# A change to a kernel

A Trainium2 kernel in raw Bass. Each change is traced through the code before it is run; then its result is given, and at the end why.

## The inputs

From the reference program:

~~~python
kernel_name = 'mk_gps_d1_gnn_r8_39b3cf'
~~~

The reference program's inputs, by name, type and shape:

~~~text
x: float32 [1250, 512]
src: int32 [20000]
dst: int32 [20000]
L0_gnn_W1: float32 [512, 512]
L0_gnn_b1: float32 [512]
L0_gnn_gamma: float32 [512]
L0_gnn_beta: float32 [512]
L0_gnn_W2: float32 [512, 512]
L0_gnn_b2: float32 [512]
L0_mix_Wq: float32 [512, 512]
L0_mix_bq: float32 [512]
L0_mix_Wk: float32 [512, 512]
L0_mix_bk: float32 [512]
L0_mix_Wv: float32 [512, 512]
L0_mix_bv: float32 [512]
L0_mix_Wo: float32 [512, 512]
L0_mix_bo: float32 [512]
L0_ffn_router_w: float32 [64, 512]
L0_ffn_w1: float32 [256, 512]
L0_ffn_b1: float32 [256]
L0_ffn_w2: float32 [512, 256]
L0_ffn_b2: float32 [512]
~~~

## The kernel

This version passes the check below. Parts that the changes do not touch are left out, as marked.

~~~python
from contextlib import ExitStack
import concourse.bass as bass
from concourse import mybir
F32 = mybir.dt.float32
F32R = mybir.dt.float32r
BF16 = mybir.dt.bfloat16
FP16 = mybir.dt.float16
I32 = mybir.dt.int32
U32 = mybir.dt.uint32
ALU = mybir.AluOpType
ACT = mybir.ActivationFunctionType
AX_X = mybir.AxisListType.X
P = 128
# ... lines 14 to 16 left out
        self.eng, self.sem, self.n = eng, sem, 0
# ... lines 18 to 21 left out
def gps_layer(nc, x, src, dst, W1, b1, gamma, beta, W2, b2, WqT, bq, WkT, bk, WvT, bv, WoT, bo,
              rwT, w1T, fb1, w2T, fb2, out):
    T, D = x.shape
    NB = -(-T // P)
    TP = NB * P
    LAST = T - (NB - 1) * P
    KC = D // P
    H = 8
    DH = D // H
    NPAIR = H // 2
    TILES = [(c, min(512, TP - c)) for c in range(0, TP, 512)]
    KTILES = [(c, min(512, T - c)) for c in range(0, T, 512)]
    NT = len(TILES)
    E = src.shape[0]
    EP = max(p for p in range(1, P + 1) if E % p == 0)
    EC = E // EP
    SC = 4 * P
    NSC = -(-E // SC) + NB
    NSC += NSC % 2
    NCH = 4 * NSC
    NE = rwT.shape[1]
# ... lines 43 to 45 left out
    NG = H * NB
# ... lines 47 to 51 left out
    with ExitStack() as ctx:
        def sb(name, shape, dt):
            return ctx.enter_context(nc.sbuf_tensor(name, shape, dt))
        def sem(name):
            return ctx.enter_context(nc.semaphore(name))
        ident = sb("ident", [P, P], F32)
        ones_m = sb("ones_m", [P, P], F32)
        mask_a = sb("mask_a", [P, P], F32)
        mask_b = sb("mask_b", [P, P], F32)
        head_ones = sb("head_ones", [P, P], F32)
        before = sb("before", [P, P], F32)
        iota_f = sb("iota_f", [P, P], F32)
# ... lines 64 to 69 left out
        rowsum = sb("rowsum", [P, NG], F32)
        negr = sb("negr", [P, NG], F32)
        negmax = sb("negmax", [P, 2], F32)
        dinv = sb("dinv", [P, NB], F32)
# ... lines 74 to 82 left out
        bkt_row = sb("bkt_row", [1, NSC], I32)
# ... lines 84 to 87 left out
        def at(name, kib, shape, dt):
            return nc.alloc_sbuf_tensor_at(name, shape, dt, offset=arena_base + int(kib * KIB))
# ... lines 90 to 94 left out
        X = at("X", 128, [P, NB, D], F32)
        QF = [at(f"qf{r}", 128 + 15 * r, [P, TP], F32) for r in range(2)]
# ... lines 97 to 103 left out
        e_dst = at("e_dst", 168.75, [EP, EC], I32)
        e_bkt = at("e_bkt", 169.5, [EP, EC], I32)
        e_bf = at("e_bf", 170.25, [EP, EC], F32)
        e_mask = at("e_mask", 171, [EP, EC], F32)
        e_cum = at("e_cum", 171.75, [EP, EC], F32)
        e_pos = at("e_pos", 172.5, [EP, EC], F32)
        e_tmp = at("e_tmp", 173.25, [EP, EC], I32)
        e_tot = at("e_tot", 174, [P, NB], F32)
        e_base = at("e_base", 174.125, [P, NB], F32)
        e_cnt = at("e_cnt", 174.25, [P, NB], F32)
        e_cnti = at("e_cnti", 174.375, [P, NB], I32)
        e_end = at("e_end", 174.5, [P, NB], F32)
        e_nsc = at("e_nsc", 174.625, [P, NB], F32)
        e_acc = at("e_acc", 174.75, [1, NSC], F32)
        e_fill = at("e_fill", 175, [P, NCH * 2 // 4], I32)
        QS = [at(f"qs{r}", 0 + 20 * r, [P, 2, TP], F32R) for r in range(2)]
        KS = [at(f"ks{r}", 10 + 20 * r, [P, TP], F32R) for r in range(2)]
        VS = [at(f"vs{r}", 15 + 20 * r, [P, NB, P], F32R) for r in range(2)]
        PT = [[at(f"pt{r}{'hl'[k]}", 40 + 20 * r + 10 * k, [P, NB, 2 * P], F32R) for k in range(2)] for r in range(2)]
        SN = [at(f"sn{r}", 80 + 5 * r, [P, T], F32) for r in range(2)]
# ... lines 124 to 147 stand in the diff
        W2_RAW = at("w2_raw", 42, [P, KC, D], F32)
        b2_all = at("b2_all", 50, [P, D], F32)
        ht = at("ht", 52, [P, 2, D], F32)
        H2 = [at("h2_hi", 60, [P, NB, D], F32R), at("h2_lo", 80, [P, NB, D], F32R)]
        row_junk = at("row_junk", 95, [P, TP], F32)
        XN = [at(f"xn{r}", kib, [P, D], F32) for r, kib in enumerate((36, 38, 3, 5))]
        X2T = [at("x2t_hi", 177, [P, KC, TP], F32R), at("x2t_lo", 40, [P, KC, TP], F32R)]
# ... lines 155 to 158 left out
        F2_RAW = at("f2_raw", 15, [P, FC, D], F32)
        F2 = [at("f2_hi", 19, [P, FC, D], F32R), at("f2_lo", 23, [P, FC, D], F32R)]
        fb2_all = at("fb2_all", 27, [P, D], F32)
        LG = at("LG", 100, [P, NB, NE], F32)
        EL = at("EL", 102.5, [P, NB, NE], F32)
# ... lines 164 to 166 left out
        zsum = at("zsum", 34.125, [P, NB], F32)
        l1neg = at("l1neg", 34.25, [P, NB], F32)
# ... lines 169 to 171 left out
        PS = ctx.enter_context(nc.psum_tensor("PS", [P, 8, 512], F32))
        ps_flat = PS[:, :, :].rearrange("p a b -> p (a b)")
        const_done = sem("const_done")
        x_pad = sem("x_pad")
        x_in = [sem(f"x_in{b}") for b in range(NB)]
        bias_in = sem("bias_in")
        edge_in = sem("edge_in")
# ... lines 179 to 187 left out
        etot_ready = sem("etot_ready")
        epre_ready = sem("epre_ready")
        scat_ready = sem("scat_ready")
        scat_done = sem("scat_done")
        edges_back = sem("edges_back")
# ... lines 193 to 202 left out
        h1_done = sem("h1_done")
# ... lines 204 to 207 left out
        ks_ps = sem("ks_ps")
        ks_read = sem("ks_read")
        qk_out = [sem("qk_out0"), sem("qk_out1")]
# ... lines 211 to 213 left out
        p_exp = sem("p_exp")
        p_pad = sem("p_pad")
        pt_ps = sem("pt_ps")
        pt_hi = sem("pt_hi")
        pt_lo = sem("pt_lo")
# ... lines 219 to 225 stand in the diff
        on_hi = sem("on_hi")
        on_lo = sem("on_lo")
        wo_in = sem("wo_in")
        wo_hi = sem("wo_hi")
        wo_lo = sem("wo_lo")
        xr_in = sem("xr_in")
        xr_b = sem("xr_b")
        wo_ps = sem("wo_ps")
        acc_done = sem("acc_done")
        e_ready = sem("e_ready")
# ... lines 236 to 239 left out
        ct_add = sem("ct_add")
# ... lines 241 to 243 left out
        dd_ready = sem("dd_ready")
        dr_ps = sem("dr_ps")
        dr_done = sem("dr_done")
# ... lines 247 to 271 left out
        el_done = sem("el_done")
# ... lines 273 to 283 left out
        def blk(b):
            return slice(b * P, (b + 1) * P)
# ... lines 286 to 288 left out
        def row_bcast(v):
            return v.rearrange("(a n) -> a n", a=1).to_broadcast([P, v.shape[0]])
        def w_view(w):
            return w.rearrange("(c p) n -> p c n", p=P)
        @block.sync
        def _(sp):
# ... lines 295 to 314 left out
            def load_head(h, slot):
# ... lines 316 to 321 left out
                sp.dma_start(VS[slot][:, :, :].bitcast(F32).rearrange("p b d -> p (b d)"),
                             v_dram[:, bass.ds(h, 1), :].rearrange("p a n -> p (a n)")).then_inc(stack_in[slot], 16)
            sp.wait_ge(v_lo, NB)
            sp.dma_start(v_dram, VV[:, :, :, :].bitcast(F32).rearrange("p h b d -> p h (b d)")).then_inc(v_out, 16)
            for j in range(2 * NPAIR):
                sp.wait_ge(qk_lo, NT * (j + 1))
                pr, d = j % NPAIR, (q_dram if j < NPAIR else k_dram)
                sp.dma_start(d[0, blk(pr), :], QH[j % 2][:, :].bitcast(F32)).then_inc(qk_out[j % 2], 16)
                sp.dma_start(d[1, blk(pr), :], QL[j % 2][:, :].bitcast(F32)).then_inc(qk_out[j % 2], 16)
                if j == NPAIR + 1:
                    sp.wait_ge(v_out, 16)
                    sp.wait_ge(qk_out[0], 32 * (NPAIR // 2 + 1))
                    load_head(0, 0)
                    load_head(1, 1)
            sp.wait_ge(qk_out[0], 32 * NPAIR)
            sp.wait_ge(qk_out[1], 32 * NPAIR)
            with sp.Fori(1, NPAIR) as p:
                for s in range(2):
# ... lines 340 to 351 stand in the diff
            sp.wait_ge(acc_done, NB)
            sp.dma_start(W2_RAW[:, :, :], w_view(W2)).then_inc(w2_in, 16)
            sp.dma_start(b2_all[:, :], row_bcast(b2)).then_inc(w2_in, 16)
            sp.wait_ge(h2_ps, NB)
            sp.dma_start(RW_RAW[:, :, :], w_view(rwT)).then_inc(f_in, 16)
            sp.dma_start(F1_RAW[:, :, :], w_view(w1T)).then_inc(f_in, 16)
            sp.dma_start(F2_RAW[:, :, :], w_view(w2T)).then_inc(f_in, 16)
            sp.dma_start(fb2_all[:, :], row_bcast(fb2)).then_inc(f_in, 16)
            for b in range(NB):
                n = P if b < NB - 1 else LAST
                sp.wait_ge(y_done, b + 1)
                sp.dma_start(out[b * P:b * P + n, :], ACC[0:n, b, :]).then_inc(out_done, 16)
            sp.wait_ge(out_done, 16 * NB)
        @block.gpsimd
        def _(gp):
            link = Chain(gp, pool)
            nc.gpsimd.memset(X[:, NB - 1, :], 0.0).then_inc(x_pad, 1)
# ... lines 369 to 377 left out
            link(nc.gpsimd.memset(head_ones[DH:P, DH:P], 1.0))
            nc.gpsimd.memset(ident[:, :], 0.0)
            link(nc.gpsimd.memset(before[:, :], 1.0))
            nc.gpsimd.affine_select(out=ident[:, :], in_=ident[:, :], compare_op=ALU.not_equal, fill=1.0,
                                    base=0, pattern=[[-1, P]], channel_multiplier=1)
            nc.gpsimd.affine_select(out=before[:, :], in_=before[:, :], compare_op=ALU.is_gt, fill=0.0,
                                    base=0, pattern=[[1, P]], channel_multiplier=-1)
            nc.gpsimd.iota(iota_f[:, :], pattern=[[1, P]], base=0, channel_multiplier=0,
                           allow_small_or_imprecise_dtypes=True)
            nc.gpsimd.iota(iota_h[:, :], pattern=[[1, TP]], base=0, channel_multiplier=0,
                           allow_small_or_imprecise_dtypes=True).then_inc(const_done, 1)
            gp.wait_ge(fill_out, 64)
            gp.wait_ge(scat_ready, 1)
            for c in range(EC):
# ... lines 392 to 413 stand in the diff
        def _(act):
            def xt_high(b):
                act.wait_ge(xt_ps, b + 1)
                nc.scalar.activation(XT[0][:, :, bass.ds(b * P, P)],
                                     PS[:, bass.ds(b % 2, 1), :].rearrange("p a (c t) -> p (a c) t", c=KC),
                                     ACT.Copy).then_inc(xt_hi, 1)
            def v_high(b):
                act.wait_ge(v_biased, b + 1)
                nc.scalar.activation(VV[:, :, bass.ds(b, 1), 0:DH].rearrange("p h a d -> p (h a) d"),
                                     vt[:, bass.ds(b % 2, 1), :].rearrange("p a (h d) -> p (a h) d", h=H),
                                     ACT.Copy).then_inc(v_hi, 1)
            xt_high(0)
            xt_high(1)
            for n in range(2):
                act.wait_ge(w_in[n], 16)
                nc.scalar.activation(WH[n][0][:, :, :], WRAW[n][:, :, :], ACT.Copy).then_inc(w_hi, 1)
# ... lines 430 to 434 left out
            for n in range(2):
                act.wait_ge(w_in[n + 2], 16)
                act.wait_ge((v_ps, h1_ps)[n], NB)
                nc.scalar.activation(WH[n][0][:, :, :], WRAW[n][:, :, :], ACT.Copy).then_inc(w_hi, 1)
# ... lines 439 to 441 left out
            for j in range(2 * NPAIR):
                pr = j % NPAIR
                bias = (bq_sb if j < NPAIR else bk_sb)[:, pr:pr + 1]
# ... lines 445 to 448 left out
                for t, (c0, w) in enumerate(TILES):
# ... lines 450 to 452 left out
                    nc.scalar.activation(QH[j % 2][:, c0:c0 + w], PS[:, n % 4, 0:w], ACT.Relu,
                                         bias=bias).then_inc(qk_act, 1)
            def exp_step(p, i):
# ... lines 456 to 459 left out
                nc.scalar.activation(PR[i % 2][:, 0:T], SN[i % 2][:, :], ACT.Exp, scale=-1.0,
                                     bias=negmax[:, i % 2:i % 2 + 1],
                                     accum_out=rowsum[:, bass.ds(g, 1)]).then_inc(p_exp, 1)
# ... lines 463 to 470 left out
            def out_step(p, k):
# ... lines 472 to 476 left out
                nc.scalar.activation(one(OM[keep, bass.ds(p, 1), cols]), PS[move, 6 + k % 2, 0:2 * P],
                                     ACT.Copy).then_inc(o_out, 1)
# ... lines 479 to 493 left out
            for r in range(2):
                act.wait_ge(qk_out[r], 32 * NPAIR)
            att_steps(0)
            with act.Fori(1, NPAIR) as p:
                att_steps(p)
            hi_step(NPAIR - 1, 2 * NB - 1)
            for k in range(NB - 2, NB):
# ... lines 501 to 509 stand in the diff
            def one_hot(i, par, wait=True):
                nc.scalar.activation(oh_dist[par][:, :], iota_h[:, :], ACT.Abs, scale=-1.0,
                                     bias=e_sf[:, bass.ds(i * 4 + 3, 1)]).then_inc(oh_dist_done, 1)
                act.wait_ge(oh_dist_done, i + 1)
                if wait:
                    act.wait_ge(ct_ps, i - 1)
# ... lines 516 to 521 stand in the diff
                one_hot(k * 2, 0)
                one_hot(k * 2 + 1, 1)
            act.wait_ge(ct_add, NB + NSC)
            for b in range(NB // 2):
                if b > 0:
                    act.wait_ge(deg_half, b)
                nc.scalar.activation(row_junk[:, :], CT[:, b, :], ACT.Copy, accum_out=deg[:, b:b + 1]).then_inc(deg_half, 1)
            act.wait_ge(deg_half, NB // 2)
            for b in range(NB):
                if b == NB // 2:
                    act.wait_ge(deg_dve, 1)
# ... lines 533 to 545 stand in the diff
                scale, bias = small[:, c:c + 1], small[:, KC + c:KC + c + 1]
                nc.scalar.activation(GR[0][:, c, :], G[:, c, :], ACT.Relu, scale=scale, bias=bias)
                nc.scalar.activation(G[:, c, :], G[:, c, :], ACT.Relu, scale=scale, bias=bias).then_inc(gr_relu, 1)
            act.wait_ge(g_ps, KC * NT)
            with act.Fori(0, NB) as b:
                act.wait_ge(h2_b, b + 1)
                nc.scalar.activation(one(H2[0][:, bass.ds(b, 1), :]), one(ht[:, bass.ds(b % 2, 1), :]), ACT.Copy,
                                     scale=dinv[:, bass.ds(b, 1)]).then_inc(h2_hi, 1)
            act.wait_ge(f_in, 64)
            for raw, hi in ((RW_RAW, RW[0]), (F1_RAW, F1[0]), (F2_RAW, F2[0])):
                nc.scalar.activation(hi[:, :, :], raw[:, :, :], ACT.Copy).then_inc(f_hi, 1)
            def x2t_high(b):
                act.wait_ge(x2t_ps, b + 1)
                nc.scalar.activation(X2T[0][:, :, blk(b)], PS[:, 2 + b % 2, :].rearrange("p (c t) -> p c t", c=KC),
                                     ACT.Copy).then_inc(x2t_hi, 1)
            def gelu(t, f):
                n, (c0, w) = FC * t + f, TILES[t]
                act.wait_ge(u_ps, n + 1)
                nc.scalar.activation(HF[:, f, c0:c0 + w], PS[:, (6, 7, 0)[n % 3], 0:w], ACT.Gelu,
                                     bias=fb1_sb[:, f:f + 1]).then_inc(u_gelu, 1)
                act.wait_ge(u_gelu, n + 1)
                nc.scalar.activation(HFH[0][:, f, c0:c0 + w], HF[:, f, c0:c0 + w], ACT.Copy).then_inc(u_hi, 1)
            for b in range(8):
                x2t_high(b)
            act.wait_ge(a2_ps, NB)
            gelu(0, 0)
            gelu(0, 1)
            x2t_high(8)
            x2t_high(9)
            for t in (1, 2):
# ... lines 576 to 584 stand in the diff
            link = Chain(ve, dve)
            def rsqrt(out_t, in_t, n):
                t, ti = nt_a[:, 0:n], nt_i[:, 0:n]
                link(V.tensor_scalar(ti, in_t.bitcast(I32), 1, None, ALU.logical_shift_right))
                link(V.tensor_scalar(out_t.bitcast(I32), ti, float(-0x5F3759DF), -1.0, ALU.add, ALU.mult))
                for _ in range(3):
                    link(V.scalar_tensor_tensor(t, out_t, -0.5, out_t, ALU.mult, ALU.mult))
                    link(V.tensor_tensor(t, t, in_t, ALU.mult))
                    link(V.scalar_tensor_tensor(out_t, t, 1.5, out_t, ALU.add, ALU.mult))
            def layernorm(b0, b1, src_of, dst_of, free, arrived, done):
                for b in range(b0, b1):
                    arrived(b)
                    last = V.bn_stats(ln_st[:, b, :], src_of(b))
                link(last)
                for b in range(b0, b1):
                    last = V.bn_aggr(ln_mv[:, b, :], ln_st[:, b, :])
                link(last)
                link(V.tensor_scalar(var_c[:, b0:b1], ln_mv[:, b0:b1, 1], EPS_LN, None, ALU.add))
                rsqrt(rstd[:, b0:b1], var_c[:, b0:b1], b1 - b0)
                for b in range(b0, b1):
# ... lines 605 to 624 stand in the diff
                                ALU.subtract).then_inc(w_lo, 1)
            def xt_low(b):
                ve.wait_ge(xt_hi, b + 1)
                V.tensor_tensor(XT[1][:, :, bass.ds(b * P, P)],
                                PS[:, bass.ds(b % 2, 1), :].rearrange("p a (c t) -> p (a c) t", c=KC),
                                XT[0][:, :, bass.ds(b * P, P)].bitcast(F32), ALU.subtract).then_inc(xt_lo, 1)
            def v_bias(b):
                ve.wait_ge(v_ps, b + 1)
                V.tensor_tensor(one(vt[:, bass.ds(b % 2, 1), :]), one(PS[:, bass.ds(b % 2 + 2, 1), :]), bv_all[:, :],
                                ALU.add).then_inc(v_biased, 1)
            def h1_bias(b):
                ve.wait_ge(h1_ps, b + 1)
                V.tensor_tensor(one(H1[:, bass.ds(b, 1), :]), one(PS[:, bass.ds(b % 2 + 4, 1), :]), b1_all[:, :],
                                ALU.add).then_inc(h1_done, 1)
            def v_low(b):
                ve.wait_ge(v_hi, b + 1)
                V.tensor_tensor(VV[:, :, bass.ds(b, 1), DH:P].rearrange("p h a d -> p (h a) d"),
                                vt[:, bass.ds(b % 2, 1), :].rearrange("p a (h d) -> p (a h) d", h=H),
                                VV[:, :, bass.ds(b, 1), 0:DH].rearrange("p h a d -> p (h a) d").bitcast(F32),
                                ALU.subtract).then_inc(v_lo, 1)
            xt_low(0)
# ... lines 646 to 657 stand in the diff
                h1_bias(b)
                v_low(b)
                xt_low(b + 2)
            ve.wait_ge(v_lo, NB - 3)
            v_bias(NB - 2)
            h1_bias(NB - 2)
# ... lines 664 to 670 left out
            def edge_offsets():
                ve.wait_ge(epre_ready, 1)
# ... lines 673 to 688 left out
            def edge_places():
                link(V.tensor_copy(e_tmp[:, :], e_pos[:, :]))
                link(V.tensor_scalar(pos_i[:, :], e_tmp[:, :], 2, P - 1, ALU.logical_shift_right, ALU.bitwise_and))
                link(V.tensor_scalar(pos_i[:, :], pos_i[:, :], float(NCH), None, ALU.mult))
                link(V.tensor_scalar(e_bkt[:, :], e_tmp[:, :], 9, 2, ALU.logical_shift_right, ALU.logical_shift_left))
                link(V.tensor_tensor(pos_i[:, :], pos_i[:, :], e_bkt[:, :], ALU.add))
                link(V.tensor_scalar(e_tmp[:, :], e_tmp[:, :], 3, None, ALU.bitwise_and))
                link(V.tensor_tensor(pos_i[:, :], pos_i[:, :], e_tmp[:, :], ALU.add))
                link(V.tensor_scalar(pairs[:, :, 0], e_dst[:, :], P - 1, None, ALU.bitwise_and))
                V.tensor_copy(pairs[:, :, 1], e_src[:, :]).then_inc(scat_ready, 1)
            def superchunk_offsets():
                link(V.memset(e_acc[:, :], 0.0))
                for b in range(NB):
# ... lines 702 to 708 stand in the diff
                for t, (c0, w) in enumerate(TILES):
                    n, c = NT * j + t, slice(c0, c0 + w)
                    ve.wait_ge(qk_act, n + 1)
                    V.tensor_tensor(lo[:, c], f[:, c], hi[:, c].bitcast(F32), ALU.subtract).then_inc(qk_lo, 1)
                if j == 0:
                    edge_offsets()
# ... lines 715 to 721 left out
            ve.wait_ge(ks_ps, 1)
# ... lines 723 to 727 left out
            def neg_step(p, i):
# ... lines 729 to 732 left out
                V.tensor_scalar(SN[i % 2][:, :], ps_flat[:, 0:T], negr[:, bass.ds(g, 1)], None, ALU.mult, ALU.min,
                                accum_out=negmax[:, i % 2:i % 2 + 1]).then_inc(s_neg, 1)
            def lo_step(p, i):
                g = p * (2 * NB) + i
                q = slice((i % 2) * P, (i % 2 + 1) * P)
                for part, (b0, b1) in enumerate(PARTS):
                    ve.wait_ge(pt_hi, g * 2 + (part + 1))
                    V.tensor_tensor(PT[i // 2 % 2][1][:, b0:b1, q], pt_banks(b0, b1),
                                    PT[i // 2 % 2][0][:, b0:b1, q].bitcast(F32), ALU.subtract).then_inc(pt_lo, 1)
# ... lines 742 to 748 left out
            ve.wait_ge(ks_ps, 1)
            for s in range(2):
                V.memset(PR[s][:, T:TP], 0.0).then_inc(p_pad, 1)
            att_steps(0)
            with ve.Fori(1, NPAIR) as p:
                att_steps(p)
# ... lines 755 to 793 stand in the diff
                    ve.wait_ge(ct_ps, i - 1)
                for j in range(4):
                    col = bass.ds(i * 4 + j, 1)
                    if j < 3:
                        V.tensor_scalar(OHS[4 * par + j][:, :], iota_h[:, :], e_sf[:, col], None, ALU.is_equal)
                    V.tensor_scalar(OHD[4 * par + j][:, :], iota_h[:, 0:P], e_df[:, col], None,
                                    ALU.is_equal).then_inc(oh_dve, 1)
            def add_counts(i, par):
                off = ve.value_load(bkt_row[0:1, bass.ds(i, 1)], min_val=0, max_val=(NB - 1) * TP)
                ve.wait_ge(ct_ps, i + 1)
                ve.wait_ge(ct_add, i + NB)
                V.tensor_tensor(ct_flat[:, bass.ds(off, T)], ps_flat[:, par * 2048:par * 2048 + T],
                                ct_flat[:, bass.ds(off, T)], ALU.add).then_inc(ct_add, 1)
# ... lines 807 to 833 left out
            def channel_stats(c):
# ... lines 835 to 840 left out
                for t, (c0, w) in enumerate(KTILES):
                    last = V.bn_stats(ln_st[:, t, :], G[:, c, c0:c0 + w])
# ... lines 843 to 897 left out
            def hidden_low(t):
                c0, w = TILES[t]
# ... lines 900 to 925 left out
            for b in range(NB):
                last = V.max(top8[:, b, :], LG[:, b, :])
            link(last)
            for b in range(NB):
                last = V.max_index(idx8[:, b, :], top8[:, b, :], LG[:, b, :])
# ... lines 931 to 950 left out
            ve.wait_ge(el_done, NB)
# ... lines 952 to 955 left out
            for b in range(NB):
                V.scalar_tensor_tensor(ACC[:, b, :], fb2_all[:, :], gate[:, b:b + 1], ACC[:, b, :],
                                       ALU.mult, ALU.add).then_inc(y_b, 1)
            for b in range(NB):
                ve.wait_ge(y_ps, b + 1)
                ve.wait_ge(y_b, b + 1)
                V.scalar_tensor_tensor(ACC[:, b, :], PS[:, 1 + b % 3, :], gate[:, b:b + 1], ACC[:, b, :],
                                       ALU.mult, ALU.add).then_inc(y_done, 1)
        @block.tensor
        def _(pe):
            MM = nc.tensor.matmul
            def product(out_t, pairs_t):
                steps = [(a[i], b[j]) for a, b in pairs_t for i, j in ((0, 0), (0, 1), (1, 0))]
                for s, (l, r) in enumerate(steps):
# ... lines 970 to 978 stand in the diff
                    pe.wait_ge(xt_lo, b - 1)
                for c in range(KC):
                    last = nc.tensor.transpose(PS[:, b % 2, c * P:(c + 1) * P], X[:, b, c * P:(c + 1) * P], ident[:, :])
                last.then_inc(xt_ps, 1)
            transpose_x(0)
            transpose_x(1)
            for b in range(NB):
                pe.wait_ge(xt_lo, b + 1)
                for n, (ready, used) in enumerate(((v_ps, v_biased), (h1_ps, h1_done))):
                    if b == 0:
                        pe.wait_ge(w_lo, n + 1)
                    if b >= 2:
                        pe.wait_ge(used, b - 1)
                    product(PS[:, 2 + 2 * n + b % 2, :], [([XT[l][:, c, blk(b)] for l in range(2)],
                                                           [WH[n][l][:, c, :] for l in range(2)])
# ... lines 994 to 999 stand in the diff
                for b in range(NB):
                    g = 2 * NB * (j - NPAIR) + b
                    last = MM(PS[:, 6, g:g + NB + 1:NB], QF[j % 2][:, blk(b)], head_ones[:, DH - 1:DH + 1],
                              start=True, stop=True)
                if j == 2 * NPAIR - 1:
                    last.then_inc(ks_ps, 1)
                else:
                    last.then_inc(ks_read, 1)
            for j in range(2 * NPAIR):
# ... lines 1009 to 1011 left out
                for t, (c0, w) in enumerate(TILES):
# ... lines 1013 to 1023 left out
            def scores(p, i):
# ... lines 1025 to 1029 left out
                for part in range(2):
                    for t, (c0, w) in enumerate(KTILES):
                        last = MM(PS[:, t, 0:w], QS[s][:, part, blk(i % NB)], KS[s][:, c0:c0 + w],
                                  start=part == 0, stop=part == 1)
                last.then_inc(s_ready, 1)
            def transposes(p, i):
                g = p * (2 * NB) + i
                pe.wait_ge(p_exp, g + 1)
                for part, (b0, b1) in enumerate(PARTS):
                    if not (first(p) and i == 0):
                        pe.wait_ge(pt_lo, g * 2 - (1 - part))
                    for b in range(b0, b1):
                        last = nc.tensor.transpose(PS[:, 3 + b // 4, b % 4 * P:(b % 4 + 1) * P], PR[i % 2][:, blk(b)],
                                                   ident[:, :])
                    last.then_inc(pt_ps, 1)
            def values(p, k, half):
                if half == 0:
                    pe.wait_ge(pt_lo, p * (4 * NB) + 4 * (k + 1))
                    if not (first(p) and k < 2):
                        pe.wait_ge(o_out, p * NB + k - 1)
                for b in range(half * NB // 2, (half + 1) * NB // 2):
                    for part in range(2):
                        last = MM(PS[:, 6 + k % 2, 0:2 * P], VS[k // (NB // 2)][:, b, :], PT[k % 2][part][:, b, :],
                                  start=b == 0 and part == 0, stop=b == NB - 1 and part == 1)
                if half == 1:
                    last.then_inc(av_done, 1)
# ... lines 1056 to 1066 left out
                        values(p - 1, k + NB, half)
            pe.wait_ge(p_pad, 2)
            att_steps(0)
            with pe.Fori(1, NPAIR) as p:
                att_steps(p)
            transposes(NPAIR - 1, 2 * NB - 1)
# ... lines 1073 to 1098 stand in the diff
                for j in range(4):
                    if j < 3:
                        pe.wait_ge(oh_dve, i * 4 + (j + 1))
                    else:
                        pe.wait_ge(oh_dve, i * 4 + 4)
                        pe.wait_ge(oh_act, i + 1)
                    for t, (c0, w) in enumerate(KTILES):
                        last = MM(PS[:, 4 * par + t, 0:w], OHD[4 * par + j][:, :], OHS[4 * par + j][:, c0:c0 + w],
# ... lines 1107 to 1122 stand in the diff
                    last = MM(PS[:, n % 8, 0:w], HS[l][:, b, c * P:(c + 1) * P], CTR[:, b, c0:c0 + w],
                              start=b == 0 and l == 0, stop=b == NB - 1 and l == 1)
                if b == NB - 1:
                    last.then_inc(g_ps, 1)
            for b in range(NB):
                pe.wait_ge(ct_ready, b + 1)
# ... lines 1129 to 1134 stand in the diff
                    pe.wait_ge(g_done, n - 7)
                for b in range(NB):
                    agg1(n, b)
            def h2_part(b, c):
                for k, (i, j) in enumerate(((0, 0), (0, 1), (1, 0))):
                    last = MM(PS[:, (b + 4) % 8, :], GR[i][:, c, blk(b)], W2H[j][:, c, :],
                              start=c == 0 and k == 0, stop=c == KC - 1 and k == 2)
                if c == KC - 1:
                    last.then_inc(h2_ps, 1)
            pe.wait_ge(w2_lo, 1)
            pe.wait_ge(g_done, KC * NT - 3)
# ... lines 1146 to 1149 left out
            pe.wait_ge(g_done, KC * NT)
# ... lines 1151 to 1156 left out
            def agg2(b):
# ... lines 1158 to 1161 left out
                for d in range(NB):
                    if b == 0:
                        pe.wait_ge(h2_lo, d + 1)
                    for l in range(2):
                        last = MM(PS[:, A2_BANKS[b % 4], :], CTR[:, d, blk(b)], H2[l][:, d, :],
                                  start=d == 0 and l == 0, stop=d == NB - 1 and l == 1)
                last.then_inc(a2_ps, 1)
            def transpose_x2(b):
# ... lines 1170 to 1172 left out
                for c in range(KC):
                    last = nc.tensor.transpose(PS[:, 2 + b % 2, c * P:(c + 1) * P], XN[b % 4][:, c * P:(c + 1) * P],
# ... lines 1175 to 1262 left out
~~~

## The check

Each version is built for the chip and then run in the instruction-level simulator with its race detector on. The run must end, and the outputs must be finite and agree with the reference within bounds. A version can fail by a data race, a semaphore race, a deadlock, NaN or inf, wrong values, a read of memory that it has not written, or a refusal by the build. The simulator fills memory that was never written with NaN and refuses most reads of bytes that still belong to an earlier tile. The race detector takes semaphore waits and drains, with what follows from them, as order. Queue order serves between TensorE's matmuls and transposes, except in the row-tile case below; on another engine it does not order a compute instruction's write after an earlier compute instruction's read, whatever the distance. It also counts as data races, when nothing orders them, two engines on one PSUM bank and 32-partition quadrant, reads included; two matmuls from different row tiles of one tiling mode into one bank and quadrant; and two Pool instructions in which different Q7 cores both read or both write the same 16 partitions, the cores being counted from each operand's start partition. A wait on an engine's compute instruction covers its earlier compute instructions. Most reads of SBUF or PSUM bytes last written under another tensor's name are refused, padding included.

## Change 1, to the kernel above

~~~diff
--- before.py
+++ after.py
@@ -124,24 +124,24 @@
         PR = [at(f"pr{r}", 90 + 5 * r, [P, TP], F32) for r in range(2)]
         OP = at("OP", 100, [P, NPAIR, TP], F32)
         OM = at("OM", 120, [P, NPAIR, TP], F32)
-        DG = [at(f"dg{r}", 80 + 5 * r, [P, NB, P], F32) for r in range(2)]
         ON = [at("on_hi", 40, [P, NPAIR, TP], F32R), at("on_lo", 60, [P, NPAIR, TP], F32R)]
         WO = [at("wo_hi", 0, [P, KC, D], F32R), at("wo_lo", 8, [P, KC, D], F32R)]
         WO_RAW = at("wo_raw", 140, [P, KC, D], F32)
-        XR = at("XR", 16, [P, NB, D], F32)
-        bo_all = at("bo_all", 36, [P, D], F32)
+        bo_all = at("bo_all", 148, [P, D], F32)
+        head_rows = at("head_rows", 150, [P, D], F32)
+        sums_t = at("sums_t", 80, [H, TP], F32)
         ACC = at("ACC", 157, [P, NB, D], F32)
         CT = at("CT", 105, [P, NB, TP], F32)
         CTR = at("CTR", 105, [P, NB, TP], F32R)
         OHS = [at(f"ohs{r}", 80 + 2.5 * r, [P, TP], BF16) for r in range(8)]
-        OHD = [at(f"ohd{r}", 100 + 0.25 * r, [P, P], BF16) for r in range(8)]
-        e_load = at("e_load", 102, [P, NCH, 2], I32)
-        e_df = at("e_df", 103.625, [P, NCH], F32)
+        OHD = [at(f"ohd{r}", 28 + 0.25 * r, [P, P], BF16) for r in range(8)]
+        e_load = at("e_load", 24, [P, NCH, 2], I32)
+        e_df = at("e_df", 26, [P, NCH], F32)
         oh_dist = [at(f"oh_dist{r}", 60 + 2.5 * r, [P, TP], BF16) for r in range(2)]
-        e_sf = at("e_sf", 36, [P, NCH], F32)
-        DGD = at("DGD", 16, [P, NB, P], F32)
+        e_sf = at("e_sf", 27, [P, NCH], F32)
         HS = [at("hs_hi", 60, [P, NB, D], F32R), at("hs_lo", 80, [P, NB, D], F32R)]
         G = at("G", 16, [P, KC, TP], F32)
+        roots_t = at("roots_t", 100, [1, TP], F32)
         dinv_all = at("dinv_all", 36, [P, TP], F32)
         GR = [at("gr_hi", 177, [P, KC, TP], F32R), at("gr_lo", 16, [P, KC, TP], F32R)]
         W2H = [at("w2_hi", 0, [P, KC, D], F32R), at("w2_lo", 8, [P, KC, D], F32R)]
@@ -219,7 +219,10 @@
         av_done = sem("av_done")
         o_out = sem("o_out")
         rinv_done = sem("rinv_done")
-        diag_done = sem("diag_done")
+        edges_placed = sem("edges_placed")
+        rt_ps = sem("rt_ps")
+        head_rows_done = sem("head_rows_done")
+        rt_done = sem("rt_done")
         o_sum = sem("o_sum")
         r_ps = sem("r_ps")
         on_f = sem("on_f")
@@ -340,12 +343,6 @@
                     sp.wait_ge(av_done, (p - 1) * NB + (s + 1) * (NB // 2))
                     load_head(p * 2 + s, s)
             sp.wait_ge(av_done, NG // 2)
-            sp.dma_start(WO_RAW[:, :, :], w_view(WoT)).then_inc(wo_in, 16)
-            sp.wait_ge(x_pad, 2)
-            sp.dma_start(XR[:, 0:NB - 1, :], x[0:(NB - 1) * P, :].rearrange("(b p) d -> p b d", p=P)).then_inc(xr_in, 16)
-            sp.dma_start(XR[0:LAST, NB - 1, :], x[(NB - 1) * P:T, :]).then_inc(xr_in, 16)
-            sp.dma_start(bo_all[:, :], row_bcast(bo)).then_inc(xr_in, 16)
-            sp.wait_ge(on_lo, NPAIR * NT)
             sp.wait_ge(scat_done, 16 * EC)
             sp.dma_start(e_load[:, :, :].rearrange("p c t -> p (c t)"),
                          e_dram.rearrange("(p c) t -> p (c t)", p=P)).then_inc(edges_back, 16)
@@ -392,22 +389,37 @@
                 nc.gpsimd.indirect_dma_start(
                     out=e_dram, out_offset=bass.IndirectOffsetOnAxis(ap=pos_i[:, c:c + 1], axis=0),
                     in_=pairs[:, c, :], in_offset=None).then_inc(scat_done, 16)
-            gp.wait_ge(av_done, NG // 2)
-            nc.gpsimd.memset(XR[:, NB - 1, :], 0.0).then_inc(x_pad, 1)
-            gp.wait_ge(rinv_done, 1)
-            for p in range(NPAIR):
-                gp.wait_ge(r_ps, p * NT)
-                for s in range(2):
-                    nc.gpsimd.tensor_tensor(
-                        DG[s][:, :, :], ident[:, None, :].to_broadcast([P, NB, P]),
-                        rowsum[:, p * (2 * NB) + s * NB:p * (2 * NB) + (s + 1) * NB].rearrange("p (a b) -> p a b", b=1).to_broadcast([P, NB, P]),
-                        ALU.mult).then_inc(diag_done, 1)
+            gp.wait_ge(edges_placed, 1)
+            gp.wait_ge(h1_done, NB)
+            gp.wait_ge(ks_ps, 1)
+            gp.wait_ge(qk_out[0], 32 * NPAIR)
+            gp.wait_ge(qk_out[1], 32 * NPAIR)
+            nc.gpsimd.memset(ACC[:, NB - 1, :], 0.0).then_inc(x_pad, 1)
+            gp.wait_ge(x_pad, 2)
+            gp.dma_start(ACC[:, 0:NB - 1, :], x[0:(NB - 1) * P, :].rearrange("(b p) d -> p b d", p=P)).then_inc(xr_in, 16)
+            gp.dma_start(ACC[0:LAST, NB - 1, :], x[(NB - 1) * P:T, :]).then_inc(xr_in, 16)
+            gp.dma_start(bo_all[:, :], row_bcast(bo)).then_inc(xr_in, 16)
+            gp.dma_start(WO_RAW[:, :, :], w_view(WoT)).then_inc(wo_in, 16)
+            link(nc.gpsimd.memset(head_rows[:, :], 1.0))
+            link(nc.gpsimd.affine_select(out=head_rows[:, :], in_=head_rows[:, :], compare_op=ALU.is_ge, fill=0.0,
+                                         base=0, pattern=[[1, D]], channel_multiplier=-DH))
+            nc.gpsimd.affine_select(out=head_rows[:, :], in_=head_rows[:, :], compare_op=ALU.is_ge, fill=0.0,
+                                    base=DH - 1, pattern=[[-1, D]], channel_multiplier=DH).then_inc(head_rows_done, 1)
             gp.wait_ge(xr_in, 48)
-            nc.gpsimd.tensor_tensor(XR[:, :, :], XR[:, :, :], bo_all[:, None, :].to_broadcast([P, NB, D]),
+            nc.gpsimd.tensor_tensor(ACC[:, :, :], ACC[:, :, :], bo_all[:, None, :].to_broadcast([P, NB, D]),
                                     ALU.add).then_inc(xr_b, 1)
-            gp.wait_ge(dd_ready, 1)
-            nc.gpsimd.tensor_tensor(DGD[:, :, :], ident[:, None, :].to_broadcast([P, NB, P]),
-                                    dinv[:, :, None].to_broadcast([P, NB, P]), ALU.mult).then_inc(diag_done, 1)
+            for p in range(NPAIR - 1):
+                gp.wait_ge(o_out, NB * (p + 1))
+                nc.gpsimd.tensor_tensor(OP[:, p, :], OP[:, p, :], OM[:, p, :], ALU.add).then_inc(o_sum, 1)
+            gp.wait_ge(wo_lo, 1)
+            gp.wait_ge(xr_b, 1)
+            nc.gpsimd.memset(CT[:, 7:NB, :], 0.0)
+            gp.wait_ge(o_sum, NPAIR)
+            nc.gpsimd.memset(CT[:, 3:7, :], 0.0)
+            gp.wait_ge(on_lo, NPAIR * NT)
+            link(nc.gpsimd.memset(CT[:, 0:3, :], 0.0))
+            for b in range(NB):
+                nc.gpsimd.tensor_copy(CT[:, b, b * P:(b + 1) * P], ident[:, :]).then_inc(ct_add, 1)
         def one(ap3):
             return ap3.rearrange("p a d -> p (a d)")
         @block.scalar
@@ -501,9 +513,12 @@
                 out_step(NPAIR - 1, k)
             act.wait_ge(wo_in, 16)
             nc.scalar.activation(WO[0][:, :, :], WO_RAW[:, :, :], ACT.Copy).then_inc(wo_hi, 1)
-            for p in range(NPAIR):
-                for t, (c0, w) in enumerate(TILES):
-                    act.wait_ge(on_f, NT * p + t + 1)
+            act.wait_ge(rt_ps, 1)
+            nc.scalar.activation(sums_t[:, :], ps_flat[0:H, 3 * 512:3 * 512 + TP], ACT.Copy).then_inc(rt_done, 1)
+            act.wait_ge(av_done, NG // 2)
+            for t, (c0, w) in enumerate(TILES):
+                for p in range(NPAIR):
+                    act.wait_ge(on_f, NPAIR * t + p + 1)
                     nc.scalar.activation(ON[0][:, p, c0:c0 + w], OP[:, p, c0:c0 + w], ACT.Copy).then_inc(on_hi, 1)
             act.wait_ge(w2_in, 32)
             nc.scalar.activation(W2H[0][:, :, :], W2_RAW[:, :, :], ACT.Copy).then_inc(w2_hi, 1)
@@ -516,6 +531,7 @@
                 nc.scalar.activation(OHS[4 * par + 3][:, :], oh_dist[par][:, :], ACT.Relu, scale=-1.0,
                                      bias=ones_m[:, 0:1]).then_inc(oh_act, 1)
             act.wait_ge(e_ready, 1)
+            act.wait_ge(wo_ps, NB)
             one_hot(0, 0, wait=False)
             one_hot(1, 1, wait=False)
             with act.Fori(1, NSC // 2) as k:
@@ -533,13 +549,16 @@
                 nc.scalar.activation(CTR[:, b, :], CT[:, b, :], ACT.Copy).then_inc(ct_ready, 1)
                 if b == 1:
                     act.wait_ge(dd_ready, 1)
+                    act.wait_ge(rt_ps, 2)
+                    nc.scalar.activation(roots_t[:, :], ps_flat[0:1, 5 * 512:5 * 512 + TP], ACT.Copy).then_inc(rt_done, 1)
                 if b >= 1:
                     nc.scalar.activation(HS[0][:, b - 1, :], H1[:, b - 1, :], ACT.Copy,
                                          scale=dinv[:, b - 1:b]).then_inc(hs_hi, 1)
+                if 3 <= b < 3 + NT:
+                    c0, w = TILES[b - 3]
+                    act.wait_ge(dr_ps, b - 2)
+                    nc.scalar.activation(dinv_all[:, c0:c0 + w], PS[:, 6 + (b - 3) % 2, 0:w], ACT.Copy).then_inc(dr_done, 1)
             nc.scalar.activation(HS[0][:, NB - 1, :], H1[:, NB - 1, :], ACT.Copy, scale=dinv[:, NB - 1:NB]).then_inc(hs_hi, 1)
-            for t, (c0, w) in enumerate(TILES):
-                act.wait_ge(dr_ps, t + 1)
-                nc.scalar.activation(dinv_all[:, c0:c0 + w], PS[:, 6 + t % 2, 0:w], ACT.Copy).then_inc(dr_done, 1)
             act.wait_ge(hs_lo, NB)
             for c in range(KC):
                 act.wait_ge(bn_done, max(c, 1))
@@ -576,9 +595,9 @@
                 for f in range(FC):
                     gelu(t, f)
             act.wait_ge(top_done, 1)
-            with act.Fori(0, NB) as b:
-                nc.scalar.activation(one(EL[:, bass.ds(b, 1), :]), one(LG[:, bass.ds(b, 1), :]), ACT.Exp,
-                                     bias=l1neg[:, bass.ds(b, 1)], accum_out=zsum[:, bass.ds(b, 1)]).then_inc(el_done, 1)
+            for b in range(NB):
+                nc.scalar.activation(EL[:, b, :], LG[:, b, :], ACT.Exp, bias=l1neg[:, b:b + 1],
+                                     accum_out=zsum[:, b:b + 1]).then_inc(el_done, 1)
         @block.vector
         def _(ve):
             V = nc.vector
@@ -605,20 +624,11 @@
                     free(b)
                     V.tensor_scalar(dst_of(b), src_of(b), ln_mv[:, b, 0:1], rstd[:, b:b + 1],
                                     ALU.subtract, ALU.mult).then_inc(done, 1)
-            ve.wait_ge(edge_in, 32)
-            ve.wait_ge(const_done, 1)
-            link(V.tensor_scalar(e_bkt[:, :], e_dst[:, :], 7, None, ALU.logical_shift_right))
-            link(V.tensor_copy(e_bf[:, :], e_bkt[:, :]))
-            def bucket_total(b):
-                V.tensor_scalar(e_mask[:, :], e_bf[:, :], iota_f[0:EP, bass.ds(b, 1)], None, ALU.is_equal, ALU.add,
-                                accum_out=e_tot[0:EP, bass.ds(b, 1)]).then_inc(etot_ready, 1)
-            bucket_total(0)
-            with ve.Fori(1, NB) as b:
-                ve.wait_ge(etot_ready, b)
-                bucket_total(b)
-            for b0, b1 in ((0, 2), (2, 6), (6, NB)):
+            def layernorm_1(b0, b1):
                 layernorm(b0, b1, lambda b: X[:, b, :], lambda b: X[:, b, :], lambda b: None,
                           lambda b: ve.wait_ge(x_in[b], 16), xn_ready)
+            layernorm_1(0, 2)
+            layernorm_1(2, 6)
             def weight_low(n):
                 ve.wait_ge(w_hi, n + 1)
                 V.tensor_tensor(WH[n % 2][1][:, :, :], WRAW[n % 2][:, :, :], WH[n % 2][0][:, :, :].bitcast(F32),
@@ -646,12 +656,24 @@
             xt_low(1)
             weight_low(0)
             weight_low(1)
+            layernorm_1(6, NB)
+            ve.wait_ge(edge_in, 32)
+            ve.wait_ge(const_done, 1)
+            link(V.tensor_scalar(e_bkt[:, :], e_dst[:, :], 7, None, ALU.logical_shift_right))
+            link(V.tensor_copy(e_bf[:, :], e_bkt[:, :]))
+            def bucket_total(b):
+                V.tensor_scalar(e_mask[:, :], e_bf[:, :], iota_f[0:EP, b:b + 1], None, ALU.is_equal, ALU.add,
+                                accum_out=e_tot[0:EP, b:b + 1]).then_inc(etot_ready, 1)
             ve.wait_ge(bias_in, 16 * 7)
             for b in range(2):
                 v_bias(b)
                 h1_bias(b)
                 v_low(b)
                 xt_low(b + 2)
+                for e in range(b * NB // 2, (b + 1) * NB // 2):
+                    if e > 0:
+                        ve.wait_ge(etot_ready, e)
+                    bucket_total(e)
             with ve.Fori(2, NB - 2) as b:
                 ve.wait_ge(v_lo, b - 1)
                 v_bias(b)
@@ -702,7 +724,8 @@
                     link(V.scalar_tensor_tensor(e_acc[:, :], iota_f[0:1, 0:NSC], e_end[0:1, b:b + 1], e_acc[:, :],
                                                 ALU.is_ge, ALU.add))
                 link(V.tensor_scalar(e_acc[:, :], e_acc[:, :], float(NB - 1), float(TP), ALU.min, ALU.mult))
-                link(V.tensor_copy(bkt_row[:, :], e_acc[:, :]))
+                V.tensor_copy(bkt_row[:, :], e_acc[:, :]).then_inc(edges_placed, 1)
+                ve.wait_ge(edges_placed, 1)
             EDGE_J = (NB + 1) // 2
             for j in range(2 * NPAIR):
                 f, hi, lo = QF[j % 2], QH[j % 2], QL[j % 2]
@@ -755,39 +778,38 @@
             lo_step(NPAIR - 1, 2 * NB - 1)
             ve.wait_ge(p_exp, NG)
             V.reciprocal(rowsum[:, :], rowsum[:, :]).then_inc(rinv_done, 1)
-            ve.wait_ge(wo_hi, 1)
-            V.tensor_tensor(WO[1][:, :, :], WO_RAW[:, :, :], WO[0][:, :, :].bitcast(F32), ALU.subtract).then_inc(wo_lo, 1)
             ve.wait_ge(o_out, NG // 2)
-            for p in range(NPAIR):
-                V.tensor_tensor(OP[:, p, :], OP[:, p, :], OM[:, p, :], ALU.add).then_inc(o_sum, 1)
-            for p in range(NPAIR):
-                for t, (c0, w) in enumerate(TILES):
-                    n, c = NT * p + t, slice(c0, c0 + w)
-                    ve.wait_ge(r_ps, n + 1)
-                    ve.wait_ge(o_sum, p + 1)
-                    V.tensor_tensor(OP[:, p, c], PS[:, n % 4, 0:w], OP[:, p, c], ALU.mult).then_inc(on_f, 1)
-                    if n > 0:
-                        pp, (cc, ww) = (n - 1) // NT, TILES[(n - 1) % NT]
-                        ve.wait_ge(on_hi, n)
-                        V.tensor_tensor(ON[1][:, pp, cc:cc + ww], OP[:, pp, cc:cc + ww],
-                                        ON[0][:, pp, cc:cc + ww].bitcast(F32), ALU.subtract).then_inc(on_lo, 1)
-            cc, ww = TILES[-1]
-            ve.wait_ge(on_hi, NPAIR * NT)
-            V.tensor_tensor(ON[1][:, NPAIR - 1, cc:cc + ww], OP[:, NPAIR - 1, cc:cc + ww],
-                            ON[0][:, NPAIR - 1, cc:cc + ww].bitcast(F32), ALU.subtract).then_inc(on_lo, 1)
+            V.tensor_tensor(OP[:, NPAIR - 1, :], OP[:, NPAIR - 1, :], OM[:, NPAIR - 1, :], ALU.add).then_inc(o_sum, 1)
+            ve.wait_ge(o_sum, NPAIR)
+            def normalise(t, p):
+                n, (c0, w) = NPAIR * t + p, TILES[t]
+                ve.wait_ge(r_ps, n + 1)
+                V.tensor_tensor(OP[:, p, c0:c0 + w], PS[:, n % 3, 0:w], OP[:, p, c0:c0 + w], ALU.mult).then_inc(on_f, 1)
+            def normal_low(t, p):
+                n, (c0, w) = NPAIR * t + p, TILES[t]
+                ve.wait_ge(on_hi, n + 1)
+                V.tensor_tensor(ON[1][:, p, c0:c0 + w], OP[:, p, c0:c0 + w], ON[0][:, p, c0:c0 + w].bitcast(F32),
+                                ALU.subtract).then_inc(on_lo, 1)
+            steps = [(t, p) for t in range(NT) for p in range(NPAIR)]
+            for n, (t, p) in enumerate(steps):
+                normalise(t, p)
+                if n == 1:
+                    ve.wait_ge(wo_hi, 1)
+                    V.tensor_tensor(WO[1][:, :, :], WO_RAW[:, :, :], WO[0][:, :, :].bitcast(F32),
+                                    ALU.subtract).then_inc(wo_lo, 1)
+                if n > 0:
+                    normal_low(*steps[n - 1])
+            normal_low(*steps[-1])
+            ve.wait_ge(edges_back, 16)
+            V.tensor_copy(e_df[:, :], e_load[:, :, 0])
+            V.tensor_copy(e_sf[:, :], e_load[:, :, 1]).then_inc(e_ready, 1)
+            ve.wait_ge(e_ready, 1)
             ve.wait_ge(xr_b, 1)
             with ve.Fori(0, NB) as b:
                 ve.wait_ge(wo_ps, b + 1)
                 V.tensor_tensor(one(ACC[:, bass.ds(b, 1), :]), one(PS[:, bass.ds(b % 4 + 4, 1), :]),
-                                one(XR[:, bass.ds(b, 1), :]), ALU.add).then_inc(acc_done, 1)
-            ve.wait_ge(on_lo, NPAIR * NT)
-            link(V.memset(CT[:, :, :], 0.0))
-            for b in range(NB):
-                V.tensor_copy(CT[:, b, b * P:(b + 1) * P], ident[:, :]).then_inc(ct_add, 1)
-            ve.wait_ge(edges_back, 16)
-            V.tensor_copy(e_df[:, :], e_load[:, :, 0])
-            V.tensor_copy(e_sf[:, :], e_load[:, :, 1]).then_inc(e_ready, 1)
-            ve.wait_ge(e_ready, 1)
+                                one(ACC[:, bass.ds(b, 1), :]), ALU.add).then_inc(acc_done, 1)
+            ve.wait_ge(ct_add, NB)
             ct_flat = CT[:, :, :].rearrange("p b t -> p (b t)")
             def one_hots(i, par, wait=True):
                 if wait:
@@ -970,9 +992,6 @@
                     last = MM(out_t, l, r, start=s == 0, stop=s == len(steps) - 1)
                 return last
             pe.wait_ge(const_done, 1)
-            pe.wait_ge(etot_ready, NB)
-            MM(PS[:, 7, 0:NB], before[0:EP, :], e_tot[0:EP, :], start=True, stop=True)
-            MM(PS[:, 7, 64:64 + NB], ones_m[0:EP, :], e_tot[0:EP, :], start=True, stop=True).then_inc(epre_ready, 1)
             def transpose_x(b):
                 pe.wait_ge(xn_ready, b + 1)
                 if b >= 2:
@@ -994,6 +1013,10 @@
                                                           for c in range(KC)]).then_inc(ready, 1)
                 if b + 2 < NB:
                     transpose_x(b + 2)
+                if b == NB - 3:
+                    pe.wait_ge(etot_ready, NB)
+                    MM(PS[:, 7, 0:NB], before[0:EP, :], e_tot[0:EP, :], start=True, stop=True)
+                    MM(PS[:, 7, 64:64 + NB], ones_m[0:EP, :], e_tot[0:EP, :], start=True, stop=True).then_inc(epre_ready, 1)
             pe.wait_ge(v_biased, NB)
             def key_sums(j):
                 pe.wait_ge(qk_act, NT * (j + 1))
@@ -1073,26 +1096,35 @@
             values(NPAIR - 1, NB - 2, 1)
             values(NPAIR - 1, NB - 1, 0)
             values(NPAIR - 1, NB - 1, 1)
-            for p in range(NPAIR):
-                pe.wait_ge(diag_done, 2 * (p + 1))
-                for t, (c0, w) in enumerate(TILES):
-                    n, tb = NT * p + t, slice(c0 // P, (c0 + w) // P)
-                    if n >= 4:
-                        pe.wait_ge(on_f, n - 3)
-                    else:
-                        pe.wait_ge(pt_lo, 2 * NG)
-                    for s, mask in enumerate((mask_a, mask_b)):
-                        last = MM(PS[:, n % 4, 0:w], mask[:, :], DG[s][:, tb, :].rearrange("p b t -> p (b t)"),
-                                  start=s == 0, stop=s == 1)
-                    last.then_inc(r_ps, 1)
+            pe.wait_ge(pt_lo, 2 * NG)
+            pe.wait_ge(rinv_done, 1)
+            for b in range(NB):
+                last = nc.tensor.transpose(ps_flat[0:H, 3 * 512 + b * P:3 * 512 + (b + 1) * P], rowsum[:, b:NG:NB], ident[:, :])
+            last.then_inc(rt_ps, 1)
+            def spread_sums(t):
+                c0, w = TILES[t]
+                for p in range(NPAIR):
+                    n = NPAIR * t + p
+                    if n >= 3:
+                        pe.wait_ge(on_f, n - 2)
+                    MM(PS[:, n % 3, 0:w], head_rows[0:H, blk(p)], sums_t[:, c0:c0 + w], start=True, stop=True).then_inc(r_ps, 1)
+            def project(t):
+                pe.wait_ge(on_lo, NPAIR * (t + 1))
+                for b in range(TILES[t][0] // P, (TILES[t][0] + TILES[t][1]) // P):
+                    if b >= 4:
+                        pe.wait_ge(acc_done, b - 3)
+                    product(PS[:, 4 + b % 4, :], [([ON[l][:, c, blk(b)] for l in range(2)],
+                                                   [WO[l][:, c, :] for l in range(2)]) for c in range(KC)]).then_inc(wo_ps, 1)
+            pe.wait_ge(rt_done, 1)
+            pe.wait_ge(head_rows_done, 1)
+            spread_sums(0)
+            spread_sums(1)
             pe.wait_ge(wo_lo, 1)
-            pe.wait_ge(on_lo, NPAIR * NT)
             pe.wait_ge(o_out, NG // 2)
-            for b in range(NB):
-                if b >= 4:
-                    pe.wait_ge(acc_done, b - 3)
-                product(PS[:, 4 + b % 4, :], [([ON[l][:, c, blk(b)] for l in range(2)], [WO[l][:, c, :] for l in range(2)])
-                                              for c in range(KC)]).then_inc(wo_ps, 1)
+            project(0)
+            spread_sums(2)
+            project(1)
+            project(2)
             def counts(i, par, wait=True):
                 if wait:
                     pe.wait_ge(ct_add, i + NB - 1)
@@ -1107,16 +1139,19 @@
                                   start=j == 0, stop=j == 3)
                 last.then_inc(ct_ps, 1)
             pe.wait_ge(acc_done, NB)
+            pe.wait_ge(on_f, NPAIR * NT)
             with pe.Fori(0, NSC // 2) as k:
                 counts(k * 2, 0)
                 counts(k * 2 + 1, 1)
             pe.wait_ge(ct_add, NB + NSC)
-            pe.wait_ge(diag_done, 2 * NPAIR + 1)
-            for t, (c0, w) in enumerate(TILES):
-                if t >= 2:
-                    pe.wait_ge(dr_done, t - 1)
-                MM(PS[:, 6 + t % 2, 0:w], ones_m[:, :], DGD[:, c0 // P:(c0 + w) // P, :].rearrange("p b t -> p (b t)"),
-                   start=True, stop=True).then_inc(dr_ps, 1)
+            pe.wait_ge(dd_ready, 1)
+            for b in range(NB):
+                last = nc.tensor.transpose(ps_flat[0:1, 5 * 512 + b * P:5 * 512 + (b + 1) * P], dinv[:, b:b + 1], ident[:, :])
+            last.then_inc(rt_ps, 1)
+            pe.wait_ge(rt_done, 2)
+            def spread_roots(t):
+                c0, w = TILES[t]
+                MM(PS[:, 6 + t % 2, 0:w], ones_m[0:1, :], roots_t[:, c0:c0 + w], start=True, stop=True).then_inc(dr_ps, 1)
             def agg1(n, b):
                 c, (c0, w) = n // NT, TILES[n % NT]
                 for l in range(2):
@@ -1129,6 +1164,12 @@
                 pe.wait_ge(hs_lo, b + 1)
                 for n in range(2 * NT):
                     agg1(n, b)
+                if b == 1:
+                    spread_roots(0)
+                    spread_roots(1)
+                if b == 3:
+                    pe.wait_ge(dr_done, 1)
+                    spread_roots(2)
             pe.wait_ge(dr_done, NT)
             for n in range(2 * NT, KC * NT):
                 if n >= 8:
~~~

### Trace

1. The diff in order:
 - Addresses: DG, XR and DGD go. bo_all moves to 148 and head_rows is new at 150. sums_t is new at 80 and roots_t at 100. OHD, e_load, e_df and e_sf move to 24-30.
 - Semaphores: diag_done goes; edges_placed, rt_ps, head_rows_done and rt_done come.
 - SP: the loads of WO and x move to Pool, and the wait on on_lo before e_load goes.
 - Pool: fills ACC, builds head_rows, adds the bias, sums three OP pairs, zeroes CT in three parts and copies identities.
 - Act: copies sums_t and roots_t, ON runs tile-major, dinv_all is interleaved, and the EL loop is unrolled.
 - DVE: edge work moves later, normalise is reordered, and acc reads ACC in place.
 - PE: edge prefix moves, the sums are transposed in banks 3-5 and spread in banks 0-2, project uses banks 4-7, and the roots use banks 5-7.

2. Sizes. W2_RAW spans 42 to 50 and holds KC*D floats, so D = 512 and KC = 4. `x2t_high(9)` and the 20 KiB H2 spacing give NB = 10, so TP = 1280. NT = 3 with widths 512, 512, 256; NPAIR = 4, DH = 64, NG = 80. One CT block is 1280*4 = 5 KiB, so CT covers 105 to 155.

3. Do the moved edge buffers collide? e_load is at 24 with NCH*8 bytes. The old gap to e_df bounds this by 1.625 KiB, so it ends by 25.625; e_df ends by 26.82, e_sf by 27.82, and OHD fills 28 to 30. WO ends at 16. The KS/QS slots at 20-40 are read by scores and VS[0] at 15-20 by values, all covered by SP's wait `av_done, NG // 2`, since PE runs in order. This closes.

4. The ACC load on Pool. ACC is 157-177, over the e_* buffers up to e_fill. edges_placed comes after the last e_acc read, fill_out 64 was waited, h1_done NB covers the bias adds, and ks_ps and both qk_out waits cover the QF and QH/QL uses. The memset increments x_pad to 2, and the wait on 2 precedes the DMA into the same last block. WO_RAW at 140-148 overlaps qf1 at 143-148: its PE reads end at ks_ps, and its DVE reads precede qk_out. Where pairs and the other early buffers lie is in lines left out.

5. head_rows values. Row h keeps columns with col - 64h >= 0 and 63 - col + 64h >= 0, so exactly head h's 64 columns. Both selects and the memset are linked, and PE waits head_rows_done. The contraction has K = 8 partitions from 0 on both operands. Correct.

6. Transposed sums. `rowsum[:, b:NG:NB]` takes eight columns p*20 + s*10 + b, which is head 2p+s. The output is [8,128] at bank 3 + b//4, within banks 3-5. pt_lo 160 frees these, and rt_done is waited before project writes banks 4 and 5. sums_t overlays sn0; exp reads are earlier on Act and rt_ps follows rinv_done, which follows p_exp 80.

7. OP sums. Pool adds p = 0..2 at o_out 10, 20, 30, and DVE adds p = 3 at o_out 40. Two engines increment o_sum, but both waits ask for 4, the total. Act is then writing only later pairs, other bytes of OP and OM. This closes.

8. Pool now zeroes CT in parts:
 `gp.wait_ge(wo_lo, 1)`, `gp.wait_ge(xr_b, 1)`, `nc.gpsimd.memset(CT[:, 7:NB, :], 0.0)`.
 Blocks 7, 8 and 9 start at 140, 145 and 150, so the write covers 140 to 155. Beneath it lie WO_RAW (140-148; last read is the wo_lo subtraction), bo_all (148-150; last read is the xr_b add) and head_rows (150-152). Which wait frees head_rows?

9. Its readers are the spread matmuls: `MM(PS[:, n % 3, 0:w], head_rows[0:H, blk(p)], ...)`, n = 0..11. DVE issues the WO[1] subtraction after normalise n = 1, so wo_lo = 1 implies only r_ps >= 2, meaning matmuls 0 and 1 are finished. Matmul 3 waits on_f 1, matmul 4 waits on_f 2, and matmul 7 waits on_f 5. For n = 8..11, `spread_sums(2)` comes after project(0), which itself needs wo_lo and on_lo 4. Those four reads of head_rows are issued after wo_lo has been reached, with no wait on Pool's memset.

10. Could another Pool wait delay the memset? Before it come o_out 10, 20, 30, head_rows_done through its own queue, xr_in 48 and xr_b; none concerns r_ps. The o_sum and on_lo waits come after it and guard only CT[3:7] (120-140) and CT[0:3] (105-120). No PE wait depends on that memset: ct_add is awaited only in counts, after the spreads. So neither direction is ordered for n >= 2, and the bytes at 150-152 on partitions 0-7 are shared. The memset can also really zero head_rows before spread_sums(2), destroying the third tile's normalisation.

11. The remaining CT parts. o_sum 4 ends every OM read, and on_lo 12 ends the OP reads, since normal_low is the last reader. roots_t at 100-105 is clear of CT.

12. Roots tail. dd_ready leads to the transposes into banks 5-7, then rt_ps 2, Act's copy, and rt_done 2 before any agg1. agg1 n < 6 uses banks 0-5, and spreads use banks 6, 7 and then 6 after dr_done 1. Act at b = 3 needs dr_ps 1, which PE gives after agg block 1, needing ct_ready 2 and the hs pair for block 1, issued at b = 2. No cycle.

13. Forecast. The decisive fault is Pool's memset of CT[7:10] against PE's reads of head_rows, unordered on every schedule for matmuls 2 to 11. A refused read under the wrong name, or wrong values, could follow from the same overlap, but the missing order is the primary fault and the likeliest first report. A data race is expected.

Verdict before the run: it fails with a data race (chance of passing: 4 in 100).

### Result

The version failed with a data race.

~~~text
RaceCondition: Single-core race (core 0)
WRITE(CT_111) without proper synchronization with prior op READ(head_rows_108) which is PE instruction #2705, but this WRITE is only synchronized with PE instructions through #2702.
Prior Instruction I-6024 :  PE Matmult wait:S[on_f]>=2 out=[dt.float32@PS_set+512:[[4096, 128], [1, 512]]] in=[dt.float32@sums_t_109_set+512:[[1280, 8], [1, 512]], dt.float32@head_rows_108_set:[[512, 8], [1, 128]]] start_tensor_calc=True stop_tensor_calc=True tile_size=(32, 128) tile_position=(0, 0)  update:S[r_ps]++1
Current Instruction I-874 :  PL Memset wait:S[xr_b]>=1 out=[dt.float32@CT_111_set+8960:[[12800, 128], [1, 3840]]] mode=Const constant=0 
~~~

## Trying a fix

Step 9 found this fault: the read is spread matmul n = 4, which waits `on_f` >= 2. The write at `CT` offset 8960 is block 7 onward, 3840 floats from 140 to 155, and reaches `head_rows` at 150-152. The repair must hold block 9 alone until `r_ps` 12, which `on_lo` 12 implies.

~~~diff
--- before.py
+++ after.py
@@ -414,8 +414,9 @@
             gp.wait_ge(wo_lo, 1)
             gp.wait_ge(xr_b, 1)
-            nc.gpsimd.memset(CT[:, 7:NB, :], 0.0)
+            nc.gpsimd.memset(CT[:, 7:NB - 1, :], 0.0)
             gp.wait_ge(o_sum, NPAIR)
             nc.gpsimd.memset(CT[:, 3:7, :], 0.0)
             gp.wait_ge(on_lo, NPAIR * NT)
+            nc.gpsimd.memset(CT[:, NB - 1, :], 0.0)
             link(nc.gpsimd.memset(CT[:, 0:3, :], 0.0))
             for b in range(NB):
~~~

The early memset now ends at 150, below `head_rows`. Block 9 follows `on_lo` 12, for which DVE has waited on all twelve `r_ps` increments, so every spread read is ordered before it. The linked memset behind it also covers it before the identity copies. No spread or projection waits on `ct_add`, so no cycle arises. The remaining risk is a later fault that this race hid, for example among the buffers moved to 24-30 or in left-out lines. Chance of passing: 85 in 100.

The patched version passed the check.

The run confirms that holding block 9 back removes the race and uncovers no further fault; the patched version was not run on a chip. The patch cures the fault and gives up only the early clearing of block 9. The try's "The repair must hold block 9 alone" is too strong in its "must": placing `head_rows` where `CT` does not reach would also serve. The shortened memset and the added one were tested together.

## Why change 1 failed

A buffer may be overwritten by another engine only once its last read is known to have finished, and the three-part clear guarded the third tenant of blocks 7 to 9 with waits chosen for the other two. The rule is the check's: one engine's write over bytes that another engine reads needs an order between the two that semaphore waits or drains give. The Trainium skill's architecture page says that engines run in parallel and that unsynced access to the same memory is a real hazard. A chip could be harmed: zeroed `head_rows` would make later normalisation factors zero (not run).

Before the change DVE cleared `CT` in one memset after `on_lo` 12, and `head_rows` did not exist.

The trace in hindsight. The forecast was right; steps 8 to 10 decided it. Step 3, "The KS/QS slots at 20-40", is false: QS[1] and KS[1] fill 20 to 35, and 35 to 40 is VS[1]. Step 5, "Both selects and the memset are linked", is false of the second select: only the memset and the first select are wrapped in `link`, and the second increments `head_rows_done`, for which PE waits. Step 10 lists "head_rows_done" among the Pool waits, but Pool only increments it; PE waits on it. Step 10, "ct_add is awaited only in counts", is false: PE also has `pe.wait_ge(ct_add, NB + NSC)`, likewise after the spreads. None changes the finding. Step 4 left early tenants of the moved buffers to left-out lines; the patched version, which keeps those placements, reports nothing there.

To carry over. When a large buffer is cleared in parts under separate waits, list every buffer beneath each part and check that its wait covers the last reader, including a new small constant read by matmuls issued after that wait can pass.
